# A change to a kernel

A Trainium2 kernel in raw Bass. Each change is traced through the code before it is run; then its result is given, and at the end why.

## The inputs

The reference program's inputs, by name, type and shape:

~~~text
x: float32 [6250, 128]
src: int32 [200000]
dst: int32 [200000]
L0_gnn_W1: float32 [128, 128]
L0_gnn_b1: float32 [128]
L0_gnn_W2: float32 [128, 128]
L0_gnn_b2: float32 [128]
L1_gnn_W_neigh: float32 [128, 128]
L1_gnn_b_neigh: float32 [128]
L1_gnn_W_edge: float32 [128, 256]
L1_gnn_b_edge: float32 [128]
L1_gnn_W_lin: float32 [128, 256]
L1_gnn_b_lin: float32 [128]
~~~

## The kernel

This version passes the check below. Parts that the changes do not touch are left out, as marked.

~~~python
from contextlib import ExitStack
import concourse.bass as bass
from concourse import mybir
P = 128
N_NODES, N_EDGES, D = 6250, 200000, 128
NB = -(-N_NODES // P)
LAST = N_NODES - (NB - 1) * P
G = 4
NG = -(-NB // G)
NBP = NG * G
GC = G * P
CH = 7
NCH = NB // CH
# ... lines 14 to 22 left out
def gnn(nc, x, src, dst, W1, b1, W2, b2, Wn, bn, We, be, Wl, bl, out):
    f32, bf16, i32, u8 = mybir.dt.float32, mybir.dt.bfloat16, mybir.dt.int32, mybir.dt.uint8
# ... lines 25 to 28 left out
    ds = bass.ds
    adj = nc.dram_tensor("adj", (NG, NCH, P, CH, GC), bf16, kind="Internal").ap()
    rows = nc.dram_tensor("slot_rows", (2, NB, NB, P), u8, kind="Internal").ap()
# ... lines 32 to 34 left out
    with ctx:
        def sb(name, shape, dt, c=ctx):
            return c.enter_context(nc.sbuf_tensor(name, shape, dt))
        def ps(name, shape, c):
            return c.enter_context(nc.psum_tensor(name, shape, f32))
        def sem(name):
            return ctx.enter_context(nc.semaphore(name))
        def wait(eng, s, value):
            if not isinstance(value, int) or value > 0:
                eng.wait_ge(s, value)
        xN = sb("xN", [P, NBP, D], f32)
        hT = sb("hT", [P, NBP * P], f32)
        dinvT = sb("dinvT", [P, NBP * P], f32)
        tab = sb("tab", [P, NB, 2, NB], bf16)
# ... lines 49 to 70 stand in the diff
            idS = sb("idS", [P, NT], bf16, c0)
            idD = sb("idD", [P, NT], bf16, c0)
            iotaS = sb("iotaS", [P, NB, WIN], bf16, c0)
            iotaR = sb("iotaR", [P, P, WIN], bf16, c0)
            dbase = sb("dbase", [P, NB], f32, c0)
            c1 = ExitStack()
            with c1:
# ... lines 78 to 89 left out
                s_pre, s_edge, s_w, s_x, s_b = (sem(n) for n in ("s_pre", "s_edge", "s_w", "s_x", "s_b"))
                s_const, s_dvec, s_col, s_colps, s_colout = (
                    sem(n) for n in ("s_const", "s_dvec", "s_col", "s_colps", "s_colout"))
                s_wt, s_wtout, s_win, s_w2, s_w2out = (
                    sem(n) for n in ("s_wt", "s_wtout", "s_win", "s_w2", "s_w2out"))
                s_pool = sem("s_pool")
                with nc.Block() as block:
# ... lines 97 to 113 left out
                    def _(act):
# ... lines 115 to 127 left out
                        for t, (w, scale) in enumerate(((W12, 1.0), (W22, 2.0), (ber, 1.0))):
                            nc.scalar.activation(w[:, :], pW[0][:, t * D:(t + 1) * D], ACT.Copy,
                                                 scale=scale).then_inc(s_w2out, 1)
# ... lines 131 to 157 left out
                    def _(dve):
                        nc.vector.memset(eD[:, FULL_G, :], PAD_DST).then_inc(s_pre, 1)
                        nc.vector.memset(eS[:, FULL_G, :], 0).then_inc(s_pre, 1)
                        nc.vector.memset(xN[:, NB - 1:NBP, :], 0.0).then_inc(s_pre, 1)
                        dve.wait_ge(s_const, 7)
                        nc.vector.tensor_copy(idCol[:, :], idColF[:, :]).then_inc(s_dvec, 1)
# ... lines 164 to 174 left out
                        nc.vector.scalar_tensor_tensor(out=keyR[:, :, :], in0=blkD[:, :, :], scalar=float(NB),
                                                       in1=blkS[:, :, :], op0=ALU.mult,
                                                       op1=ALU.add).then_inc(s_dvec, 1)
# ... lines 178 to 180 left out
                        nc.vector.tensor_scalar(blkS[:, :, :].bitcast(f32), eS[:, :, :], 1.0, None,
                                                ALU.add).then_inc(s_dvec, 1)
                        nc.vector.tensor_scalar(blkD[:, :, :].bitcast(f32), eD[:, :, :], 1.0, None,
                                                ALU.add).then_inc(s_dvec, 1)
# ... lines 185 to 189 left out
                        nc.vector.tensor_reduce(lessN[:, :], less[:, :, :], axis=AX.X,
                                                op=ALU.add).then_inc(s_dvec, 1)
# ... lines 192 to 196 left out
                                nc.vector.tensor_copy(t[:, g * P:g * P + k],
                                                      pT[n % 4][:, 0:k]).then_inc(s_colout, 1)
                                n += 1
# ... lines 200 to 206 stand in the diff
                    @block.tensor
                    def _(pe):
                        pe.wait_ge(s_const, 4)
                        pe.wait_ge(s_w, 5 * 16)
                        for t, k in enumerate((0, 3, 4)):
                            nc.tensor.transpose(pW[t][:, 0:D], wld[:, k, :], ident[:, :]).then_inc(s_wt, 1)
                        pe.wait_ge(s_wtout, 3)
                        pe.wait_ge(s_b, 8 * 16)
                        nc.tensor.matmul(pW[0][:, 0:D], wld[:, 1, :], Wl2T[:, :], start=True, stop=True)
                        nc.tensor.matmul(pW[0][:, D:2 * D], wld[:, 2, :], Wl2T[:, :], start=True, stop=True)
                        nc.tensor.matmul(pW[0][:, 2 * D:3 * D], bec[:, 0:1].to_broadcast([P, P]), Wl2T[:, :],
                                         start=True, stop=True).then_inc(s_w2, 1)
                        n = 0
                        for t, r in enumerate((keyR[:, :, :], blkS[:, :, :].bitcast(f32),
                                               blkD[:, :, :].bitcast(f32))):
                            pe.wait_ge(s_dvec, 10)
                            for g in range(0, EG, 4):
                                if n >= 4:
                                    pe.wait_ge(s_colout, n - 3)
                                for k in range(min(4, EG - g)):
                                    last = nc.tensor.transpose(pT[n % 4][:, k * P:(k + 1) * P], r[:, g + k, :],
                                                               ident[:, :])
                                last.then_inc(s_colps, 1)
# ... lines 230 to 391 left out
                        def leave(b, p):
                            act.wait_ge(q_bkt, b + 1)
                            nc.scalar.activation(cntB[:, ds(b, 1), :], pB[:, 0:NB].unsqueeze(1),
                                                 ACT.Copy).then_inc(q_bktout, 1)
                            act.wait_ge(q_slot, b + 1)
                            nc.scalar.activation(tab[:, ds(b, 1)].rearrange("p o v s -> p (o v s)"),
                                                 pS[p][:, 0:2 * NB], ACT.Copy).then_inc(q_tab, 1)
# ... lines 399 to 415 left out
                        def save(b, p):
                            sp.wait_ge(q_rowout, b + 1)
                            for v in range(2):
                                sp.dma_start(rows[v][:, ds(b, 1), :].rearrange("s o r -> s (o r)"),
                                             rowS[p][v * NB:(v + 1) * NB, :]).then_inc(q_rowdma[p], 16)
# ... lines 421 to 442 left out
                            def add(g, p):
                                dve.wait_ge(n_ht, g + 1)
                                nc.vector.tensor_tensor(
                                    xN[:, ds(g * G, G), :], xN[:, ds(g * G, G), :],
                                    pH[p][:, :].rearrange("p (k d) -> p k d", d=D), ALU.add).then_inc(n_add, 1)
# ... lines 448 to 506 left out
                        def turn(g, p):
                            pe.wait_ge(n_xn, g + 1)
                            wait(pe, n_out, g - 1 + (NG if add_hT else 0))
                            for k in range(G):
                                last = nc.tensor.transpose(pN[p][:, k * P:(k + 1) * P], xn[p][:, k, :],
                                                           ident[:, :])
                            last.then_inc(n_tr, 1)
# ... lines 514 to 535 left out
                        def leave(g, p):
                            act.wait_ge(n_tr, g + 1)
                            nc.scalar.activation(hT[:, ds(g * GC, GC)], pN[p][:, :], ACT.Relu).then_inc(n_out, 1)
# ... lines 539 to 550 left out
            pD = ps("pD", [P, GC], ca)
# ... lines 552 to 564 left out
                    def hot(g, c, p, nj):
                        n = g * NCH + c
                        wait(dve, a_mm, (n - 1) * CH)
                        for j in range(nj):
                            for v in range(2):
                                last = nc.vector.tensor_tensor(
                                    ohe[p][:, j, v], iotaN[:, :, :],
                                    tab[:, ds(g * G + j, 1), v, c * CH:(c + 1) * CH].to_broadcast([P, P, CH]),
                                    ALU.is_equal)
                        last.then_inc(a_oh, 1)
                        if c == 2 and not (isinstance(g, int) and g == 0):
                            degrees(g - 1)
# ... lines 577 to 652 left out
                    def leave(g, c, p, nj):
                        n = g * NCH + c
                        wait(act, a_dma[p], (n - p) * 8)
                        wait(act, a_deg, n - 1)
                        for i in range(CH):
                            act.wait_ge(a_mm, n * CH + i + 1)
                            nc.scalar.activation(blk[p][:, i, 0:nj * P], pA[i][:, 0:nj * P], ACT.Copy,
                                                 accum_out=cntP[:, ds(g, 1), c * CH + i]).then_inc(a_ev, 1)
# ... lines 661 to 674 left out
                    def save(g, c, p, nj):
                        n = g * NCH + c
                        sp.wait_ge(a_ev, (n + 1) * CH)
                        sp.dma_start(adj[ds(g, 1), c, :, :, 0:nj * P].rearrange("o p i n -> (o p) i n"),
                                     blk[p][:, :, 0:nj * P]).then_inc(a_dma[p], 16)
# ... lines 680 to 700 left out
                def each(eng, body):
                    body(0, 0)
                    body(1, 1)
                    with eng.Fori(1, NG // 2) as i:
                        body(i * 2, 0)
                        body(i * 2 + 1, 1)
                    body(NG - 1, 0)
# ... lines 708 to 756 left out
        def gcn_block(name, bias):
            cg = ExitStack()
            with cg:
                ring = sb(name + "_ring", [P, NCH, CH, GC], bf16, cg)
                sc = [sb(f"{name}_sc{i}", [P, GC], f32, cg) for i in range(2)]
                pO = [ps(f"{name}_p{i}", [P, GC], cg) for i in range(2)]
# ... lines 763 to 766 left out
                def each(eng, body):
                    body(0, 0, G)
                    body(1, 1, G)
                    with eng.Fori(1, NG // 2) as i:
                        body(i * 2, 0, G)
                        body(i * 2 + 1, 1, G)
                    body(NG - 1, 0, 1)
                with nc.Block() as block:
# ... lines 775 to 786 left out
                    def _(pe):
                        flag = pe.value_load(ctl[0:1, FLAG:FLAG + 1], min_val=0, max_val=1)
                        def own(g, p, nj, start):
                            for k in range(nj):
                                for part in range(3):
                                    last = nc.tensor.matmul(
                                        pO[p][:, k * P:(k + 1) * P],
                                        gp[:, ds(g * G + k, 1), part, :].rearrange("p o d -> p (o d)"),
                                        identb[:, :], start=start and part == 0, stop=part == 2,
                                        skip_group_check=True)
                            return last
                        def add(g, p, nj):
                            wait(pe, g_sc, g - 1)
                            for c in range(NCH):
                                pe.wait_ge(g_in[c], g * 16 + 16)
                                for i in range(CH):
                                    for part in range(3):
                                        last = nc.tensor.matmul(
# ... lines 805 to 817 left out
                    def _(dve):
                        flag = dve.value_load(ctl[0:1, FLAG:FLAG + 1], min_val=0, max_val=1)
                        def scale(g, p, nj):
                            dve.wait_ge(g_mm, g + 1)
                            wait(dve, g_out, g - 1)
                            nc.vector.tensor_tensor(sc[p][:, 0:nj * P], pO[p][:, 0:nj * P],
                                                    dinvT[:, ds(g * GC, nj * P)], ALU.mult).then_inc(g_sc, 1)
# ... lines 825 to 847 left out
                    def _(act):
                        flag = act.value_load(ctl[0:1, FLAG:FLAG + 1], min_val=0, max_val=1)
                        def leave(g, p, nj):
                            act.wait_ge(g_sc, g + 1)
                            nc.scalar.activation(hT[:, ds(g * GC, nj * P)], sc[p][:, 0:nj * P], ACT.Relu,
                                                 bias=bias[:, 0:1]).then_inc(g_out, 1)
                        with act.If(flag > 0):
                            each(act, leave)
        table_block("t1", W1s)
        gcn_block("g1", b1c)
# ... lines 858 to 878 stand in the diff
                    @block.scalar
                    def _(act):
                        def copy(g, p):
                            wait(act, h_mm, g - 1)
                            nc.scalar.activation(hs[p][:, :], hT[:, ds(g * GC, GC)], ACT.Copy).then_inc(h_hs, 1)
                        def bias(g, p):
                            act.wait_ge(h_mm, g + 1)
                            wait(act, h_y, g - 1)
# ... lines 887 to 896 stand in the diff
                        def two(g):
                            copy(g + 1, 0)
                            bias(g, 1)
# ... lines 900 to 902 left out
                        with act.Fori(1, (NG - 3) // 2) as i:
# ... lines 904 to 907 left out
                    @block.tensor
                    def _(pe):
# ... lines 910 to 930 stand in the diff
                        through(0, 0)
                        def two(g):
# ... lines 933 to 937 left out
                        with pe.Fori(1, (NG - 3) // 2) as i:
                            two(i * 2 + 1)
                        mul(NG - 1, 0)
                        through(NG - 2, 1)
# ... lines 942 to 980 stand in the diff
                            leave(i * 2, 0)
                            leave(i * 2 + 1, 1)
                        leave(NG - 1, 0)
            posT = dinvT
# ... lines 985 to 1017 stand in the diff
                            load(0)
                            with sp.Fori(1, NB) as a:
                                load(a)
# ... lines 1021 to 1088 stand in the diff
                            nc.vector.tensor_copy(hT[:, :], sumT[:, :])
# ... lines 1090 to 1171 stand in the diff
            pO = [ps(f"f_p{i}", [P, GC], ch) for i in range(2)]
            f_in, f_mm, f_cb, f_u2, f_u3, f_dma0, f_dma1 = (
                sem("f_" + n) for n in ("in", "mm", "cb", "u2", "u3", "dma0", "dma1"))
            f_dma = (f_dma0, f_dma1)
            def each(eng, body):
                body(0, 0)
                body(1, 1)
                with eng.Fori(1, NB // 2) as i:
                    body(i * 2, 0)
                    body(i * 2 + 1, 1)
                body(NB - 1, 0)
            with nc.Block() as block:
                @block.scalar
                def _(act):
                    def load(b, p):
                        wait(act, f_mm, b - 1)
                        for k, t in enumerate((posT, hT)):
                            last = nc.scalar.activation(hb[p][:, k, :], t[:, ds(b * P, P)], ACT.Copy)
                        last.then_inc(f_in, 1)
                    each(act, load)
                @block.tensor
                def _(pe):
                    def mul(b, p):
# ... lines 1195 to 1201 stand in the diff
                def _(dve):
                    def leave(b, p):
                        dve.wait_ge(f_mm, b + 1)
                        wait(dve, f_u3, b - 1)
                        nc.vector.scalar_tensor_tensor(out=u2[p][:, :], in0=ber[:, :], scalar=cntN[:, ds(b, 1)],
                                                       in1=pO[p][:, 0:D], op0=ALU.mult,
                                                       op1=ALU.add).then_inc(f_u2, 1)
                        dve.wait_ge(f_u2, b + 1)
                        wait(dve, f_dma[p], (b - p) * 8)
                        nc.vector.scalar_tensor_tensor(out=u3[p][:, :], in0=u2[p][:, :], scalar=rcnt[:, ds(b, 1)],
                                                       in1=xN[:, ds(b, 1), :].rearrange("p o d -> p (o d)"),
                                                       op0=ALU.mult, op1=ALU.add).then_inc(f_u3, 1)
                    each(dve, leave)
                @block.sync
                def _(sp):
                    def save(b, p, n=P):
                        sp.wait_ge(f_u3, b + 1)
                        sp.dma_start(out[ds(b * P, n), :], u3[p][0:n, :]).then_inc(f_dma[p], 16)
# ... lines 1220 to 1241 left out
~~~

## The check

Each version is built for the chip and then run in the instruction-level simulator with its race detector on. The run must end, and the outputs must be finite and agree with the reference within bounds. A version can fail by a data race, a semaphore race, a deadlock, NaN or inf, wrong values, a read of memory that it has not written, or a refusal by the build. The simulator fills memory that was never written with NaN and refuses most reads of bytes that still belong to an earlier tile. The race detector takes semaphore waits and drains, with what follows from them, as order. Queue order serves between TensorE's matmuls and transposes, except in the row-tile case below; on another engine it does not order a compute instruction's write after an earlier compute instruction's read, whatever the distance. It also counts as data races, when nothing orders them, two engines on one PSUM bank and 32-partition quadrant, reads included; two matmuls from different row tiles of one tiling mode into one bank and quadrant; and two Pool instructions in which different Q7 cores both read or both write the same 16 partitions, the cores being counted from each operand's start partition. A wait on an engine's compute instruction covers its earlier compute instructions. Most reads of SBUF or PSUM bytes last written under another tensor's name are refused, padding included.

## Change 1, to the kernel above

~~~diff
--- before.py
+++ after.py
@@ -49,22 +49,22 @@
         cntN = sb("cntN", [P, NB], f32)
         ident = sb("ident", [P, P], f32)
         identb = sb("identb", [P, P], bf16)
-        onesb = sb("onesb", [P, P], bf16)
         onesf = sb("onesf", [P, P], f32)
         iotaN = sb("iotaN", [P, P, CH], bf16)
-        tri = sb("tri", [P, P], bf16)
         idCol = sb("idCol", [P, 1], f32)
         idColF = sb("idColF", [P, 1], i32)
-        W1s, W2s = sb("W1s", [P, D], f32), sb("W2s", [P, D], f32)
-        WnT, Wl1T, Wl2T = (sb(n, [P, D], f32) for n in ("WnT", "Wl1T", "Wl2T"))
-        W12, W22 = sb("W12", [P, D], f32), sb("W22", [P, D], f32)
+        WnT, Wl1T = (sb(n, [P, D], f32) for n in ("WnT", "Wl1T"))
+        Wout = sb("Wout", [P, 4, D], f32)
+        Wl2T, W12, W22, WD = (Wout[:, i, :] for i in range(4))
         b1c, b2c, bec, bnc = (sb(n, [P, 1], f32) for n in ("b1c", "b2c", "bec", "bnc"))
         bnr, blr, ber = (sb(n, [P, D], f32) for n in ("bnr", "blr", "ber"))
         epsC = sb("epsC", [P, 1], f32)
         ctl = sb("ctl", [1, 64], i32)
         FLAG = 60
-        cgp = ExitStack()
-        gp = sb("gp", [P, NBP, 3, D], bf16, cgp)
+        W1s, W2s = sb("W1s", [P, D], f32), sb("W2s", [P, D], f32)
+        onesb = sb("onesb", [P, P], bf16)
+        tri = sb("tri", [P, P], bf16)
+        gp = sb("gp", [P, NBP, 3, D], bf16)
         c0 = ExitStack()
         with c0:
             keyC = sb("keyC", [P, NT], f32, c0)
@@ -200,7 +200,7 @@
                         dve.wait_ge(s_win, 1)
                         nc.vector.tensor_copy(ctl[0:1, 0:NB], pW[1][0:1, 0:NB]).then_inc(s_dvec, 1)
                         dve.wait_ge(s_w2out, 2)
-                        nc.vector.scalar_tensor_tensor(out=W12[:, :], in0=W22[:, :], scalar=-0.5, in1=W12[:, :],
+                        nc.vector.scalar_tensor_tensor(out=WD[:, :], in0=W22[:, :], scalar=-0.5, in1=W12[:, :],
                                                        op0=ALU.mult, op1=ALU.add).then_inc(s_dvec, 1)
                         dve.wait_ge(s_dvec, 14)
                         dve.wait_ge(s_colout, n)
@@ -858,21 +858,21 @@
         table_block("t2", W2s)
         gcn_block("g2", b2c)
         norm_block("n2", True)
-        cgp.close()
         ch = ExitStack()
         with ch:
-            hp = sb("hp", [P, NBP, 2, D], f32r, ch)
             cnt1 = sb("cnt1", [P, NBP], f32, ch)
+            has = sb("has", [P, NBP], f32, ch)
             rcnt = sb("rcnt", [P, NBP], f32, ch)
             ci = ExitStack()
             with ci:
                 hs, hv, hw, zt = ([sb(f"h_{n}{i}", [P, GC], f32, ci) for i in range(2)]
                                   for n in ("hs", "hv", "hw", "zt"))
-                pG, pF, pZ, pY = ([ps(f"h_{n}{i}", [P, GC], ci) for i in range(2)]
-                                  for n in ("pg", "pf", "pz", "py"))
-                (h_c, h_hs, h_mm, h_y, h_v, h_hi, h_lo, h_t, h_t2, h_z, h_zz, h_w, h_ww) = (
-                    sem("h_" + n) for n in ("c", "hs", "mm", "y", "v", "hi", "lo", "t", "t2", "z", "zz", "w",
-                                            "ww"))
+                pF = [ps(f"h_pf{i}", [P, GC], ci) for i in range(2)]
+                pG, pZ = ps("h_pg", [P, GC], ci), ps("h_pz", [P, GC], ci)
+                pY = [ps(f"h_py{i}", [P, G, 2, D], ci) for i in range(2)]
+                (h_c, h_hs, h_mm, h_y, h_v, h_hi, h_rem, h_mid, h_lo, h_t, h_t2, h_z, h_zz, h_w) = (
+                    sem("h_" + n) for n in ("c", "hs", "mm", "y", "v", "hi", "rem", "mid", "lo", "t", "t2", "z",
+                                            "zz", "w"))
                 def four(t):
                     return t.rearrange("p (k d) -> p k d", d=D)
                 with nc.Block() as block:
@@ -887,10 +887,13 @@
                             nc.scalar.activation(hw[p][:, :], pF[p][:, :], ACT.Identity,
                                                  bias=bnc[:, 0:1]).then_inc(h_t, 1)
                             act.wait_ge(h_v, g + 1)
-                            nc.scalar.activation(hp[:, ds(g * G, G), 0, :], four(hv[p][:, :]),
+                            nc.scalar.activation(gp[:, ds(g * G, G), 0, :], four(hv[p][:, :]),
                                                  ACT.Copy).then_inc(h_hi, 1)
                             act.wait_ge(h_t, g + 1)
                             nc.scalar.activation(hT[:, ds(g * GC, GC)], hw[p][:, :], ACT.Copy).then_inc(h_t2, 1)
+                            act.wait_ge(h_rem, g + 1)
+                            nc.scalar.activation(gp[:, ds(g * G, G), 1, :], four(hv[p][:, :]),
+                                                 ACT.Copy).then_inc(h_mid, 1)
                         copy(0, 0)
                         copy(1, 1)
                         bias(0, 0)
@@ -910,21 +913,21 @@
                         def mul(g, p):
                             pe.wait_ge(h_hs, g + 1)
                             wait(pe, h_t, g - 1)
-                            wait(pe, h_v, g - 1)
-                            wait(pe, h_z, g - 1)
+                            wait(pe, h_v, g)
+                            wait(pe, h_z, g)
                             nc.tensor.matmul(pF[p][:, :], WnT[:, :], hs[p][:, :], start=True, stop=True)
                             for k in range(G):
                                 for o, W in ((pG, WnT), (pZ, Wl1T)):
-                                    last = nc.tensor.matmul(o[p][:, k * D:(k + 1) * D],
+                                    last = nc.tensor.matmul(o[:, k * D:(k + 1) * D],
                                                             hs[p][:, k * P:(k + 1) * P], W[:, :],
                                                             start=True, stop=True)
                             last.then_inc(h_mm, 1)
                         def through(g, p):
                             pe.wait_ge(h_t, g + 1)
-                            wait(pe, h_w, g - 1)
+                            wait(pe, h_w, 2 * g - 2)
                             for k in range(G):
-                                last = nc.tensor.matmul(pY[p][:, k * D:(k + 1) * D], hw[p][:, k * P:(k + 1) * P],
-                                                        Wl2T[:, :], start=True, stop=True)
+                                last = nc.tensor.matmul(pY[p][:, k, :, :], hw[p][:, k * P:(k + 1) * P],
+                                                        Wout[:, 0:2, :], start=True, stop=True)
                             last.then_inc(h_y, 1)
                         mul(0, 0)
                         mul(1, 1)
@@ -942,39 +945,48 @@
                         through(NG - 1, 0)
                     @block.vector
                     def _(dve):
-                        nc.vector.memset(cnt1[:, :], 1.0).then_inc(h_c, 1)
+                        nc.vector.memset(cnt1[:, :], 0.0).then_inc(h_c, 1)
                         dve.wait_ge(h_c, 1)
-                        nc.vector.tensor_scalar(cnt1[:, 0:NB], cntN[:, :], 1.0, None, ALU.max).then_inc(h_c, 1)
+                        nc.vector.tensor_copy(cnt1[:, 0:NB], cntN[:, :]).then_inc(h_c, 1)
                         dve.wait_ge(h_c, 2)
+                        nc.vector.tensor_scalar(has[:, :], cnt1[:, :], 1.0, None, ALU.min).then_inc(h_c, 1)
+                        dve.wait_ge(h_c, 3)
+                        nc.vector.tensor_scalar(cnt1[:, :], cnt1[:, :], 1.0, None, ALU.max).then_inc(h_c, 1)
+                        dve.wait_ge(h_c, 4)
                         nc.vector.reciprocal(rcnt[:, :], cnt1[:, :]).then_inc(h_c, 1)
-                        dve.wait_ge(h_c, 3)
+                        dve.wait_ge(h_c, 5)
+                        def add(g, p):
+                            nc.vector.tensor_tensor(xN[:, ds(g * G, G), :], xN[:, ds(g * G, G), :],
+                                                    four(zt[p][:, :]), ALU.add).then_inc(h_zz, 1)
                         def leave(g, p):
                             dve.wait_ge(h_mm, g + 1)
-                            wait(dve, h_hi, g - 1)
+                            wait(dve, h_mid, g - 1)
                             wait(dve, h_lo, g - 1)
-                            nc.vector.tensor_tensor(four(hv[p][:, :]), four(pG[p][:, :]),
+                            nc.vector.tensor_tensor(four(hv[p][:, :]), four(pG[:, :]),
                                                     bnr[:, :].unsqueeze(1).to_broadcast([P, G, D]),
                                                     ALU.add).then_inc(h_v, 1)
-                            wait(dve, h_zz, g - 1)
-                            nc.vector.tensor_tensor(four(zt[p][:, :]), four(pZ[p][:, :]),
+                            wait(dve, h_zz, 3 * g - 3)
+                            nc.vector.tensor_tensor(four(zt[p][:, :]), four(pZ[:, :]),
                                                     blr[:, :].unsqueeze(1).to_broadcast([P, G, D]),
                                                     ALU.add).then_inc(h_z, 1)
                             dve.wait_ge(h_z, g + 1)
-                            wait(dve, h_ww, g - 1)
-                            nc.vector.tensor_tensor(xN[:, ds(g * G, G), :], xN[:, ds(g * G, G), :],
-                                                    four(zt[p][:, :]), ALU.add).then_inc(h_zz, 1)
+                            add(g, p)
                             dve.wait_ge(h_hi, g + 1)
-                            nc.vector.tensor_tensor(hp[:, ds(g * G, G), 1, :], four(hv[p][:, :]),
-                                                    hp[:, ds(g * G, G), 0, :].bitcast(f32),
-                                                    ALU.subtract).then_inc(h_lo, 1)
+                            dve.wait_ge(h_v, g + 1)
+                            nc.vector.tensor_tensor(four(hv[p][:, :]), four(hv[p][:, :]),
+                                                    gp[:, ds(g * G, G), 0, :], ALU.subtract).then_inc(h_rem, 1)
                             dve.wait_ge(h_y, g + 1)
-                            dve.wait_ge(h_zz, g + 1)
-                            nc.vector.tensor_tensor(four(zt[p][:, :]), four(pY[p][:, :]),
-                                                    rcnt[:, ds(g * G, G)].unsqueeze(2).to_broadcast([P, G, D]),
-                                                    ALU.mult).then_inc(h_w, 1)
-                            dve.wait_ge(h_w, g + 1)
-                            nc.vector.tensor_tensor(xN[:, ds(g * G, G), :], xN[:, ds(g * G, G), :],
-                                                    four(zt[p][:, :]), ALU.add).then_inc(h_ww, 1)
+                            for k, f in enumerate((rcnt, has)):
+                                dve.wait_ge(h_zz, 3 * g + k + 1)
+                                nc.vector.tensor_tensor(four(zt[p][:, :]), pY[p][:, :, k, :],
+                                                        f[:, ds(g * G, G)].unsqueeze(2).to_broadcast([P, G, D]),
+                                                        ALU.mult).then_inc(h_w, 1)
+                                dve.wait_ge(h_w, 2 * g + k + 1)
+                                add(g, p)
+                            dve.wait_ge(h_mid, g + 1)
+                            dve.wait_ge(h_rem, g + 1)
+                            nc.vector.tensor_tensor(gp[:, ds(g * G, G), 2, :], four(hv[p][:, :]),
+                                                    gp[:, ds(g * G, G), 1, :], ALU.subtract).then_inc(h_lo, 1)
                         leave(0, 0)
                         leave(1, 1)
                         with dve.Fori(1, NG // 2) as i:
@@ -985,33 +997,38 @@
             cr = ExitStack()
             with cr:
                 COLS = CH * P
-                NU = 2 * NCH
-                UN = (4, 3)
                 sumT = sb("sumT", [P, NBP * P], f32, cr)
-                idr = [sumT[:, :].bitcast(u8)[:, c * 2 * COLS:(c + 1) * 2 * COLS].rearrange(
-                    "p (v n) -> p v n", v=2) for c in range(NCH)]
-                pick = [sb(f"pick{i}", [P, 2, G * P], f32r, cr) for i in range(2)]
-                put = [sb(f"put{i}", [P, P, G], f32r, cr) for i in range(2)]
-                msg = [sb(f"msg{i}", [P, G, 2, 2, D], f32r, cr) for i in range(2)]
-                agg = sb("agg", [P, 2, D], f32, cr)
-                half = sb("half", [P, NB], f32, cr)
-                pE = [ps(f"pE{i}", [P, G, P], cr) for i in range(2)]
-                pH = [ps(f"pH{i}", [P, G, 2, P], cr) for i in range(2)]
+                idr = [sumT[:, :].bitcast(u8)[:, c * 2 * COLS:(c + 1) * 2 * COLS] for c in range(NCH)]
+                agg0 = NCH * 2 * COLS // 4
+                agg = sumT[:, agg0:agg0 + 2 * D].rearrange("p (v d) -> p v d", v=2)
+                dif = sb("dif", [P, 1], f32, cr)
+                pick = [sb(f"pick{i}", [P, 2 * COLS], bf16, cr) for i in range(2)]
+                put = [sb(f"put{i}", [P, P, CH], f32r, cr) for i in range(2)]
+                msg = [sb(f"msg{i}", [P, CH, 2, 2, D], f32r, cr) for i in range(2)]
+                nega = [sb(f"nega{i}", [P, 3, D], bf16, cr) for i in range(2)]
+                pD = [ps(f"pD{i}", [P, 2 * G, P], cr) for i in range(2)]
                 pAg = ps("pAg", [P, 2, D], cr)
                 pTr = ps("pTr", [P, 2, P], cr)
                 e_in = [sem(f"e_in{c}") for c in range(NCH)]
-                (e_pick, e_put, e_gath, e_pos, e_low, e_b, e_sum, e_agg, e_tr, e_out, e_own, e_half) = (
-                    sem("e_" + n) for n in ("pick", "put", "gath", "pos", "low", "b", "sum", "agg", "tr", "out",
-                                            "own", "half"))
+                e_pick, e_put, e_neg, e_gath, e_hi, e_low, e_sum, e_agg, e_tr, e_out = (
+                    sem("e_" + n) for n in ("pick", "put", "neg", "gath", "hi", "low", "sum", "agg", "tr", "out"))
+                def each(eng, body):
+                    body(0, 0, True, False)
+                    body(1, 1, False, False)
+                    with eng.Fori(1, NB // 2) as i:
+                        body(i * 2, 0, False, False)
+                        body(i * 2 + 1, 1, False, False)
+                    body(NB - 1, 0, False, True)
                 with nc.Block() as block:
                     @block.sync
                     def _(sp):
                         flag = sp.value_load(ctl[0:1, FLAG:FLAG + 1], min_val=0, max_val=1)
                         def load(a):
                             for c in range(NCH):
-                                wait(sp, e_pick, (a - 1) * NU + 2 * c + 2)
+                                wait(sp, e_pick, (a - 1) * NCH + c + 1)
                                 for v in range(2):
-                                    sp.dma_start(idr[c][:, v, :], rows[v][ds(a, 1), c * CH:(c + 1) * CH, :]
+                                    sp.dma_start(idr[c][:, v * COLS:(v + 1) * COLS],
+                                                 rows[v][ds(a, 1), c * CH:(c + 1) * CH, :]
                                                  .rearrange("o b r -> (o b r)").partition_broadcast(P)
                                                  ).then_inc(e_in[c], 16)
                         with sp.If(flag > 0):
@@ -1021,68 +1038,58 @@
                     @block.vector
                     def _(dve):
                         flag = dve.value_load(ctl[0:1, FLAG:FLAG + 1], min_val=0, max_val=1)
-                        def hot(a, u):
-                            c, n, p = u // 2, UN[u % 2], u % 2
-                            if u % 2 == 0:
-                                dve.wait_ge(e_in[c], a * 32 + 32)
-                            wait(dve, e_gath, a * NU + u - 1)
-                            o = (u % 2) * UN[0] * P
-                            nc.vector.tensor_scalar(pick[p][:, 0, 0:n * P], idr[c][:, 0, o:o + n * P],
-                                                    idCol[:, 0:1], -1.0, ALU.is_equal, ALU.mult)
-                            nc.vector.tensor_scalar(pick[p][:, 1, 0:n * P], idr[c][:, 1, o:o + n * P],
-                                                    idCol[:, 0:1], None, ALU.is_equal).then_inc(e_pick, 1)
-                            wait(dve, e_sum, a * NU + u - 1)
-                            b0 = c * CH + (u % 2) * UN[0]
+                        def one_hot_nodes(a, c, q):
+                            p = (q + c) % 2
+                            dve.wait_ge(e_in[c], a * 32 + 32)
+                            wait(dve, e_gath, a * NCH + c - 1)
+                            nc.vector.tensor_scalar(pick[p][:, :], idr[c], idCol[:, 0:1], None,
+                                                    ALU.is_equal).then_inc(e_pick, 1)
+                        def one_hot_slots(a, c, q):
+                            p = (q + c) % 2
+                            wait(dve, e_sum, a * NCH + c - 1)
                             nc.vector.tensor_tensor(
-                                put[p][:, :, 0:n], iotaN[:, :, 0:n],
-                                tab[:, b0:b0 + n, 0, ds(a, 1)].rearrange("p b o -> p (b o)").unsqueeze(1)
-                                .to_broadcast([P, P, n]), ALU.is_equal).then_inc(e_put, 1)
-                        def low(a, u):
-                            n, p = UN[u % 2], u % 2
-                            dve.wait_ge(e_pos, a * NU + u + 1)
+                                put[p][:, :, :], iotaN[:, :, :],
+                                tab[:, c * CH:(c + 1) * CH, 0, ds(a, 1)].rearrange("p b o -> p (b o)")
+                                .unsqueeze(1).to_broadcast([P, P, CH]), ALU.is_equal).then_inc(e_put, 1)
+                        def low(a, c, q):
+                            p = (q + c) % 2
+                            dve.wait_ge(e_hi, (a * NCH + c) * 2 + 1)
+                            nc.vector.tensor_tensor(msg[p][:, :, 1, 1, :], pD[p][:, 0:CH, :],
+                                                    msg[p][:, :, 0, 1, :].bitcast(f32),
+                                                    ALU.subtract).then_inc(e_low, 1)
+                            dve.wait_ge(e_hi, (a * NCH + c) * 2 + 2)
                             nc.vector.scalar_tensor_tensor(
-                                out=msg[p][:, 0:n, 1, 0, :], in0=pE[p][:, 0:n, :], scalar=0.0,
-                                in1=msg[p][:, 0:n, 0, 0, :].bitcast(f32), op0=ALU.max,
+                                out=msg[p][:, :, 1, 0, :], in0=pD[p][:, 0:CH, :], scalar=0.0,
+                                in1=msg[p][:, :, 0, 0, :].bitcast(f32), op0=ALU.max,
                                 op1=ALU.subtract).then_inc(e_low, 1)
-                        def own(a):
-                            dve.wait_ge(e_agg, a + 1)
-                            for t in range(2):
-                                wait(dve, e_own, a * 2 + t)
-                                nc.vector.scalar_tensor_tensor(
-                                    out=agg[:, 0, :], in0=hp[:, ds(a, 1), t, :].rearrange("p o d -> p (o d)")
-                                    .bitcast(f32), scalar=half[:, ds(a, 1)], in1=agg[:, 0, :],
-                                    op0=ALU.mult, op1=ALU.add).then_inc(e_own, 1)
-                        def block_of(a):
-                            hot(a, 0)
-                            for u in range(NU):
-                                if u + 1 < NU:
-                                    hot(a, u + 1)
-                                if u == 0 and not isinstance(a, int):
-                                    own(a - 1)
-                                low(a, u)
-                        nc.vector.tensor_scalar(half[:, :], cntN[:, :], 0.5, None, ALU.mult).then_inc(e_half, 1)
-                        dve.wait_ge(e_half, 1)
+                        def block_of(a, q, first, last):
+                            def ahead(make, c):
+                                if c < NCH:
+                                    make(a, c, q)
+                                elif not last:
+                                    make(a + 1, c - NCH, 1 - q)
+                            if first:
+                                one_hot_nodes(0, 0, 0)
+                                one_hot_nodes(0, 1, 0)
+                                one_hot_slots(0, 0, 0)
+                            for c in range(NCH):
+                                low(a, c, q)
+                                ahead(one_hot_nodes, c + 2)
+                                ahead(one_hot_slots, c + 1)
                         with dve.If(flag > 0):
-                            block_of(0)
-                            with dve.Fori(1, NB) as a:
-                                block_of(a)
-                            own(NB - 1)
+                            each(dve, block_of)
                         with dve.Else():
                             nc.vector.memset(posT[:, :], 0.0)
                             nc.vector.memset(sumT[:, :], 0.0)
                             dve.drain()
-                            d1 = agg[:, 0, 0:1]
                             with dve.Fori(0, N_EDGES) as e:
                                 s = dve.value_load(src1[0:1, ds(e, 1)], min_val=0, max_val=N_NODES - 1)
                                 d = dve.value_load(dst1[0:1, ds(e, 1)], min_val=0, max_val=N_NODES - 1)
-                                nc.vector.tensor_tensor(d1, hT[:, ds(d, 1)], hT[:, ds(s, 1)], ALU.subtract)
-                                nc.vector.scalar_tensor_tensor(out=posT[:, ds(s, 1)], in0=hT[:, ds(s, 1)],
-                                                               scalar=0.5, in1=posT[:, ds(s, 1)],
-                                                               op0=ALU.mult, op1=ALU.add)
-                                nc.vector.tensor_tensor(sumT[:, ds(s, 1)], sumT[:, ds(s, 1)], hT[:, ds(d, 1)],
-                                                        ALU.add)
+                                nc.vector.tensor_tensor(dif[:, :], hT[:, ds(d, 1)], hT[:, ds(s, 1)],
+                                                        ALU.subtract)
                                 dve.drain()
-                                nc.vector.scalar_tensor_tensor(out=posT[:, ds(s, 1)], in0=d1, scalar=0.0,
+                                nc.vector.tensor_tensor(sumT[:, ds(s, 1)], sumT[:, ds(s, 1)], dif[:, :], ALU.add)
+                                nc.vector.scalar_tensor_tensor(out=posT[:, ds(s, 1)], in0=dif[:, :], scalar=0.0,
                                                                in1=posT[:, ds(s, 1)], op0=ALU.max,
                                                                op1=ALU.add)
                                 dve.drain()
@@ -1090,82 +1097,96 @@
                     @block.tensor
                     def _(pe):
                         flag = pe.value_load(ctl[0:1, FLAG:FLAG + 1], min_val=0, max_val=1)
-                        def gather(a, u):
-                            c, n, p = u // 2, UN[u % 2], u % 2
-                            pe.wait_ge(e_pick, a * NU + u + 1)
-                            wait(pe, e_low, a * NU + u - 1)
-                            wait(pe, e_b, a * NU + u - 1)
-                            b0 = c * CH + (u % 2) * UN[0]
-                            for k in range(n):
-                                minus_a, b = (pick[p][:, v, k * P:(k + 1) * P] for v in range(2))
-                                for t in range(2):
-                                    nc.tensor.matmul(pE[p][:, k, :], minus_a, hp[:, ds(a, 1), t, :].rearrange(
-                                        "p o d -> p (o d)"), start=t == 0, stop=False)
-                                for t in range(2):
-                                    nc.tensor.matmul(pE[p][:, k, :], b, hp[:, b0 + k, t, :],
-                                                     start=False, stop=t == 1)
-                                last = nc.tensor.matmul(pH[p][:, k, :, :], b, hp[:, b0 + k, :, :],
-                                                        start=True, stop=True)
+                        def gather(a, c, q):
+                            p = (q + c) % 2
+                            pe.wait_ge(e_pick, a * NCH + c + 1)
+                            wait(pe, e_low, (a * NCH + c - 1) * 2)
+                            if c == 0:
+                                pe.wait_ge(e_neg, a + 1)
+                            for k in range(CH):
+                                for t in range(3):
+                                    nc.tensor.matmul(pD[p][:, k, :], pick[p][:, k * P:(k + 1) * P],
+                                                     nega[q][:, t, :], start=t == 0, stop=False)
+                                for t in range(3):
+                                    last = nc.tensor.matmul(pD[p][:, k, :],
+                                                            pick[p][:, COLS + k * P:COLS + (k + 1) * P],
+                                                            gp[:, c * CH + k, t, :], start=False, stop=t == 2)
                             last.then_inc(e_gath, 1)
-                        def total(a, u):
-                            n, p = UN[u % 2], u % 2
-                            pe.wait_ge(e_put, a * NU + u + 1)
-                            pe.wait_ge(e_b, a * NU + u + 1)
-                            pe.wait_ge(e_low, a * NU + u + 1)
-                            if u == 0:
+                        def total(a, c, q):
+                            p = (q + c) % 2
+                            pe.wait_ge(e_put, a * NCH + c + 1)
+                            pe.wait_ge(e_hi, (a * NCH + c + 1) * 2)
+                            pe.wait_ge(e_low, (a * NCH + c + 1) * 2)
+                            if c == 0:
                                 wait(pe, e_agg, a)
-                            for k in range(n):
+                            for k in range(CH):
                                 for t in range(2):
                                     last = nc.tensor.matmul(
                                         pAg[:, :, :], put[p][:, :, k], msg[p][:, k, t, :, :],
-                                        start=u == 0 and k == 0 and t == 0,
-                                        stop=u == NU - 1 and k == n - 1 and t == 1)
+                                        start=c == 0 and k == 0 and t == 0,
+                                        stop=c == NCH - 1 and k == CH - 1 and t == 1)
                             last.then_inc(e_sum, 1)
                         def turn(a):
                             pe.wait_ge(e_agg, a + 1)
-                            pe.wait_ge(e_own, 2 * a + 2)
-                            wait(pe, e_out, a)
+                            wait(pe, e_out, a * 2)
                             for v in range(2):
                                 last = nc.tensor.transpose(pTr[:, v, :], agg[:, v, :], ident[:, :])
                             last.then_inc(e_tr, 1)
-                        def block_of(a):
-                            gather(a, 0)
-                            for u in range(NU):
-                                if u + 1 < NU:
-                                    gather(a, u + 1)
-                                total(a, u)
-                                if u == 0 and not isinstance(a, int):
+                        def block_of(a, q, first, last):
+                            if first:
+                                gather(0, 0, 0)
+                            for c in range(NCH):
+                                if c + 1 < NCH:
+                                    gather(a, c + 1, q)
+                                elif not last:
+                                    gather(a + 1, 0, 1 - q)
+                                total(a, c, q)
+                                if c == 1 and not first:
                                     turn(a - 1)
+                            if last:
+                                turn(a)
                         with pe.If(flag > 0):
-                            block_of(0)
-                            with pe.Fori(1, NB) as a:
-                                block_of(a)
-                            turn(NB - 1)
+                            each(pe, block_of)
                     @block.scalar
                     def _(act):
                         flag = act.value_load(ctl[0:1, FLAG:FLAG + 1], min_val=0, max_val=1)
+                        def negate(a, q):
+                            wait(act, e_sum, (a - 1) * NCH)
+                            nc.scalar.activation(nega[q][:, :, :], gp[:, ds(a, 1), :, :].rearrange(
+                                "p o t d -> p (o t) d"), ACT.Copy, scale=-1.0).then_inc(e_neg, 1)
+                        def first_parts(a, c, q):
+                            p = (q + c) % 2
+                            act.wait_ge(e_gath, a * NCH + c + 1)
+                            wait(act, e_sum, a * NCH + c - 1)
+                            nc.scalar.activation(msg[p][:, :, 0, 1, :], pD[p][:, 0:CH, :],
+                                                 ACT.Copy).then_inc(e_hi, 1)
+                            act.wait_ge(e_hi, (a * NCH + c) * 2 + 1)
+                            nc.scalar.activation(msg[p][:, :, 0, 0, :], msg[p][:, :, 0, 1, :].bitcast(f32),
+                                                 ACT.Relu).then_inc(e_hi, 1)
+                        def sums(a):
+                            act.wait_ge(e_sum, (a + 1) * NCH)
+                            wait(act, e_tr, a)
+                            nc.scalar.activation(agg[:, :, :], pAg[:, :, :], ACT.Copy).then_inc(e_agg, 1)
                         def save(a):
                             act.wait_ge(e_tr, a + 1)
-                            nc.scalar.activation(posT[:, ds(a * P, P)], pTr[:, 0, :], ACT.Copy)
+                            nc.scalar.activation(posT[:, ds(a * P, P)], pTr[:, 0, :], ACT.Copy).then_inc(e_out, 1)
                             nc.scalar.activation(hT[:, ds(a * P, P)], pTr[:, 1, :], ACT.Copy).then_inc(e_out, 1)
-                        def leave(a):
-                            for u in range(NU):
-                                if u == 2 and not isinstance(a, int):
+                        def block_of(a, q, first, last):
+                            if first:
+                                negate(0, 0)
+                            for c in range(NCH):
+                                first_parts(a, c, q)
+                                if c == 0 and not first:
+                                    sums(a - 1)
+                                if c == 2 and not first:
                                     save(a - 1)
-                                n, p = UN[u % 2], u % 2
-                                act.wait_ge(e_gath, a * NU + u + 1)
-                                wait(act, e_sum, a * NU + u - 1)
-                                nc.scalar.activation(msg[p][:, 0:n, 0, 0, :], pE[p][:, 0:n, :],
-                                                     ACT.Relu).then_inc(e_pos, 1)
-                                nc.scalar.activation(msg[p][:, 0:n, :, 1, :], pH[p][:, 0:n, :, :],
-                                                     ACT.Copy).then_inc(e_b, 1)
-                            act.wait_ge(e_sum, (a + 1) * NU)
-                            nc.scalar.activation(agg[:, :, :], pAg[:, :, :], ACT.Copy).then_inc(e_agg, 1)
+                                if c == 3 and not last:
+                                    negate(a + 1, 1 - q)
+                            if last:
+                                sums(a)
+                                save(a)
                         with act.If(flag > 0):
-                            leave(0)
-                            with act.Fori(1, NB) as a:
-                                leave(a)
-                            save(NB - 1)
+                            each(act, block_of)
             hb = [sb(f"f_hb{i}", [P, 2, P], f32, ch) for i in range(2)]
             u2, u3 = ([sb(f"f_{n}{i}", [P, D], f32, ch) for i in range(2)] for n in ("v", "w"))
             cb = [sb(f"f_cb{i}", [P, D], f32, ch) for i in range(2)]
@@ -1195,7 +1216,7 @@
                         pe.wait_ge(f_in, b + 1)
                         wait(pe, f_u2, b - 1)
                         nc.tensor.matmul(pO[p][:, 0:D], hb[p][:, 0, :], W22[:, :], start=True, stop=False)
-                        nc.tensor.matmul(pO[p][:, 0:D], hb[p][:, 1, :], W12[:, :], start=False,
+                        nc.tensor.matmul(pO[p][:, 0:D], hb[p][:, 1, :], WD[:, :], start=False,
                                          stop=True).then_inc(f_mm, 1)
                     each(pe, mul)
                 @block.vector
~~~

### Trace

1. Hunks in order.
 - 49: `Wl2T, W12, W22, WD` become slices of `Wout`, and `gp` becomes permanent.
 - 200: the combination goes to `WD`; `W12` stays raw.
 - 858 to 942: `hp` goes. `gp` gets three bf16 parts. `pG`, `pZ` become single, `pY` becomes [P,4,2,128]. New: `has`, `h_rem`, `h_mid`. `h_w` counts 2 and `h_zz` 3 per group.
 - 985 to 1171: units of 7 blocks. `agg` lies in `sumT`. New: `nega`, `pD`, `dif`, `e_hi`, `e_neg`. `own` goes.
 - 1195: `WD` replaces `W12`.

2. Algebra. Formerly the result was (pos + c·h/2)·W22 + (Σh_b)·(W12 − W22/2). With Σh_b = ΣD + c·h this is pos·W22 + ΣD·WD + c·h·W12. The new edge block supplies the first two terms. The third, divided by max(c,1), is min(c,1)·h·W12, which is `pY[...,1,:]` times `has`. `Wout[:, 0:2, :]` is Wl2T and W12, so k=0 goes with `rcnt` and k=1 with `has`. The values agree.

3. Weights. `W12` and `W22` are written by the printed ACT loop through `w[:, :]`. The DVE writes `WD` after `s_w2out` 2 with the same `s_dvec` increment. The `Wl2T` writer is left out; its printed readers still index it with `[:, :]`.

4. SBUF in the edge block, rounding each tensor up to 32 bytes. Base: three of 26624 = 79872; `tab` 9632; `cntN` 224; `ident`, `identb`, `onesf` 1280; `iotaN` 1792; id columns 64; `WnT`, `Wl1T` 1024; `Wout` 2048; bias columns 128; rows 1536; `epsC` 32; `ctl` 256; `W1s`, `W2s` 1024; `onesb`, `tri` 512. That is 99424. `gp` 39936 gives 139360; `cnt1`, `has`, `rcnt` give 140032; `sumT` 166656; `dif` 166688; `pick` 173856; `put` 181024; `msg` 209696; `nega` 211232. The Trainium skill's SBUF page gives about 208 KiB usable, so about 1,600 bytes remain. The c0/c1 scope grows by 512 bytes, and its total is partly left out.

5. PSUM. The block after `norm_block("n2", True)`: `pF` 2 banks, `pG` 1, `pZ` 1, `pY` 4, total 8. A `pY` k-slice is 1 KiB, so no matmul crosses a bank. Edges: `pD` 2×2, `pAg` 1, `pTr` 1. Could the last two share a bank? The old code read `pTr` on ACT at u=2 while PE filled `pAg`; under this detector that needs separate banks, and both shapes are unchanged.

6. Counts: zero, copy of 49 columns, `has`, max in place, reciprocal; waits 1, 2, 3, 4, 5 precede each next use. Padding gives has 0 and rcnt 1.

7. Single `pG`/`pZ`. mul(1) waits `h_v`≥1 and `h_z`≥1, which leave(0) raises right after its reads, before it needs `h_y`. leave(0) then needs `h_hi`≥1; ACT has done copy 0, 1 and is in bias(0). through(0) follows mul(1). For g=1, copy(2) precedes bias(1), so mul(2) can run before leave(1) waits on `h_y`≥2. Can bias(g) block on `h_rem` for ever? `h_rem` precedes the `h_y` wait in leave(g), and leave(g−1) ends once through(g−1) runs, behind mul(g), whose copy was already issued. No cycle. The bodies of the PE and ACT `two` are partly left out.

8. `hv[p]`: leave(g) waits `h_mid` and `h_lo` ≥ g−1, so group g−2 is finished. The in-place subtraction waits `h_hi` and `h_v`; mid waits `h_rem`; the third part waits `h_mid` and `h_rem`. Three bf16 parts hold about 24 bits.

9. `zt[p]`: first write at `h_zz` ≥ 3g−3, exactly group g−2. The products wait 3g+1 and 3g+2, the adds 2g+1 and 2g+2 on `h_w`, which also orders the `xN` updates. through(g) waits 2g−2, which covers both reads of `pY[p]`.

10. Edge indices: n = 7a+c, and p=(q+c)%2 is n's parity since 7 is odd. `idr` takes 12544 bytes, and `agg0` = 3136 starts just after, ending at 3392 of 6656. The load of block a waits `e_pick` ≥ 7(a−1)+c+1; each `e_in[c]` reaches 32a+32 only with both DMAs landed.

11. DVE start: nodes 0, 1, slots 0. Then low(n), nodes(n+2) at `e_gath`≥n+1, slots(n+1) at `e_sum`≥n. PE runs gather(0), gather(1), total(0), gather(2), total(1). gather(2) needs `e_low`≥2, supplied by low(0); total(0) needs `e_put` 1, `e_hi` 2, `e_low` 2. No cycle. At c=5 and 6 the makers pass to (a+1,0) and (a+1,1); for a=48 `last` stops them, and 343 picks match 343 gathers.

12. `pD[p]`: ACT reads it first, `e_hi`=2n+1 releases the DVE, while ACT's Relu reads `msg`. Do ACT and DVE ever share a bank? ACT's next `pD` read is of the other buffer; its return to this one needs gather(n+2), held by `e_low`≥2(n+1), which both DVE reads precede. `msg[p]` reuse is held by `e_sum`≥n−1, and `low` inherits it through `e_hi`.

13. `nega`: negate(a+1) at c=3 waits `e_sum`≥7a, after every gather of block a−1. gather(a+1,0) at c=6 waits `e_neg`≥a+2. For a=0, negate(0) comes first. Both operands are bf16, each accumulation has one start, and k=0..3 and 4..6 lie in two banks.

14. Drain of block a−1: sums waits `e_sum`≥7a and `e_tr`≥a−1; total(a,0) waits `e_agg`≥a. gather(a,0) was issued ahead of total(a−1,6), so ACT reaches sums. turn(a−1) follows total(a,1); gather(a,2), which ACT needs before save, precedes it. `e_out` is 2 per block and turn waits 2a. The tail turn(48), sums(48), save(48) closes.

15. Fallback: `dif` is written, drained, read twice, drained. ΣD and Σrelu(D) match step 2.

16. No fault follows from the printed lines. The riskiest access is the DVE's second `pD[p]` read in `low`; `wait(pe, e_low, (a * NCH + c - 1) * 2)` closes it against the next gather. The tight SBUF sum is the other concern, and it fits. The forecast is a pass.

Verdict before the run: it passes the check (chance of passing: 77 in 100).

### Result

The version passed the check.

## Why change 1 passed

A near version failed with a data race:

~~~text
PsumBankConflict: PSUM bank conflict (core 0): DVE READ(pD0) and the earlier Activation READ(pD0) both use PSUM bank 0, partitions 0-31, and nothing orders them: the earlier instruction is Activation instruction #1003 and engine DVE is only synchronized with Activation instructions through #1002.
Prior Instruction I-13666 : ACT Activation out=[dt.float32r@msg0_set:[[3584, 128], [512, 7], [1, 128]]] in=[dt.float32@pD0_set:[[1024, 128], [1, 896]], 0, 1, 0] func=ActivationFunctionType.Relu  update:S[e_hi]++1
[cut]
~~~

From that version to this one:

~~~diff
--- before.py
+++ after.py
@@ -1161,5 +1161,6 @@
                             nc.scalar.activation(msg[p][:, :, 0, 1, :], pD[p][:, 0:CH, :],
                                                  ACT.Copy).then_inc(e_hi, 1)
-                            nc.scalar.activation(msg[p][:, :, 0, 0, :], pD[p][:, 0:CH, :],
+                            act.wait_ge(e_hi, (a * NCH + c) * 2 + 1)
+                            nc.scalar.activation(msg[p][:, :, 0, 0, :], msg[p][:, :, 0, 1, :].bitcast(f32),
                                                  ACT.Relu).then_inc(e_hi, 1)
                         def sums(a):
~~~

The place most easily broken is `pD[p]`, which ACT and DVE both read out of PSUM. `low` starts its first subtraction on `e_hi` at 2n+1, n = a·NCH+c, the increment of ACT's Copy from `pD`. In the near version ACT's next instruction, the Relu, also read `pD[p]`. DVE was then ordered behind the Copy only, so its read and the Relu's met in bank 0, partitions 0-31. The message says exactly this: `DVE READ(pD0)` against `Activation READ(pD0)`, the prior instruction being the Relu #1003, with DVE synchronized through #1002.

The passing version lets the Relu read `msg[p][:, :, 0, 1, :].bitcast(f32)`, in SBUF, after `act.wait_ge(e_hi, (a * NCH + c) * 2 + 1)`, which makes the Copy's output visible to it. ACT thus leaves `pD[p]` before DVE enters, and it returns only after gather n+2, held by `wait(pe, e_low, (a * NCH + c - 1) * 2)`, which both DVE reads precede.

The deciding rule is the check's: two engines on one PSUM bank and quadrant need an order, reads included. The Trainium skill's PSUM page agrees, with ScalarE-read against VectorE-read measured as a `PSUM_COLLISION`; the near version would probably harm a chip run (not run).

The trace in hindsight. The forecast was right. Step 12 decided it: it asked whether ACT and DVE ever share a bank, and noted that ACT's Relu reads `msg`, the very line in which the near version differs. Step 16 names DVE's second read as the riskiest, closed "against the next gather"; that order is true, but the near version's conflict was with ACT's Relu, which only step 12 covers. The sums of step 4 recount to 211232 and about 1,600 bytes left. Steps 3, 4 and 7 lean partly on left-out lines: the `Wl2T` writer, the c0/c1 total and the bodies of `two`. The pass settles these for the build and simulator.

To carry over. When one engine's increment lets a second engine read a PSUM bank, check whether the first engine's next instruction still touches that bank and quadrant, even only to read it.
